# A change to a kernel

A Trainium2 kernel in raw Bass. Each change is traced through the code before it is run; then its result is given, and at the end why.

## The inputs

From the reference program:

~~~python
kernel_name = 'mk_vit_tower_d1_tok_img768_9ef5e4'
~~~

The reference program's inputs, by name, type and shape:

~~~text
x: float32 [4, 3, 224, 224]
L0_tok_p1_kqv_w: float32 [192, 27]
L0_tok_p1_kqv_b: float32 [192]
L0_tok_p1_proj_w: float32 [64, 64]
L0_tok_p1_proj_b: float32 [64]
L0_tok_p1_n1_g: float32 [27]
L0_tok_p1_n1_b: float32 [27]
L0_tok_p1_n2_g: float32 [64]
L0_tok_p1_n2_b: float32 [64]
L0_tok_p1_m1_w: float32 [64, 64]
L0_tok_p1_m1_b: float32 [64]
L0_tok_p1_m2_w: float32 [64, 64]
L0_tok_p1_m2_b: float32 [64]
L0_tok_p1_w: float32 [32, 64]
L0_tok_p2_kqv_w: float32 [192, 576]
L0_tok_p2_kqv_b: float32 [192]
L0_tok_p2_proj_w: float32 [64, 64]
L0_tok_p2_proj_b: float32 [64]
L0_tok_p2_n1_g: float32 [576]
L0_tok_p2_n1_b: float32 [576]
L0_tok_p2_n2_g: float32 [64]
L0_tok_p2_n2_b: float32 [64]
L0_tok_p2_m1_w: float32 [64, 64]
L0_tok_p2_m1_b: float32 [64]
L0_tok_p2_m2_w: float32 [64, 64]
L0_tok_p2_m2_b: float32 [64]
L0_tok_p2_w: float32 [32, 64]
L0_tok_proj_w: float32 [768, 576]
L0_tok_proj_b: float32 [768]
L0_attn_A: float32 [768, 16]
L0_attn_W_B: float32 [768, 16]
L0_attn_b_B: float32 [16]
L0_attn_W_C: float32 [768, 16]
L0_attn_b_C: float32 [16]
L0_attn_W_D: float32 [768, 1]
L0_attn_b_D: float32 [1]
L0_attn_p_Delta: float32 [768]
L0_ffn_enc_w: float32 [768, 64]
L0_ffn_enc_b: float32 [64]
L0_ffn_sw_w: float32 [64, 8]
L0_ffn_sw_b: float32 [8]
L0_ffn_w1: float32 [8, 768, 64]
L0_ffn_b1: float32 [8, 64]
L0_ffn_w2: float32 [8, 64, 768]
L0_ffn_b2: float32 [8, 768]
~~~

## The kernel

This version passes the check below. Parts that the changes do not touch are left out, as marked.

~~~python
from contextlib import ExitStack
import numpy as np
import concourse.bass as bass
from concourse import mybir
F32 = mybir.dt.float32
BF16 = mybir.dt.bfloat16
ALU = mybir.AluOpType
ACT = mybir.ActivationFunctionType
B = 4
IMG = 224
G = 4
F1 = 27
# ... lines 13 to 16 left out
T = 448
CH = 112
NCH = T // CH
U = 4
R1 = T // IMG
GROWS = IMG // G
# ... lines 23 to 31 left out
def after(eng, s, count):
    if count > 0:
        eng.wait_ge(s, count)
def valid(u):
    return 0 <= u < NU1
def performer1(nc, sem, x, w, c, t1):
    with ExitStack() as ctx:
        def sb(name, shape):
            return ctx.enter_context(nc.sbuf_tensor(name, shape, F32))
        ps = ctx.enter_context(nc.psum_tensor("ps1", [128, 8, 512], F32))
        def bank(k, n=T, rows=128):
            return ps[0:rows, k, 0:n]
        def pair(u):
# ... lines 45 to 49 left out
        ident = sb("ident", [128, 128])
# ... lines 51 to 154 left out
        s_st = [sem("p1_out_stored_even"), sem("p1_out_stored_odd")]
# ... lines 156 to 161 left out
        def _(sp):
# ... lines 163 to 165 left out
            for quad in range(NU1 // U):
                b, j = divmod(quad, J1)
                after(sp, s_cen, U * (quad - 1))
                for g in range(G):
                    for ch in range(3):
                        row = GROWS * g + j * (R1 * U)
# ... lines 172 to 176 left out
        def _(pool):
# ... lines 178 to 181 left out
            for u in range(NU1):
                b, s = divmod(u, BU1)
                pool.wait_ge(s_ob, u + 1)
                for p in range(2):
                    for gl_ in range(2):
                        row = 1 + GROWS * (2 * p + gl_) + R1 * s
                        dst = bass.AP(t1.tensor, b * (E * T1ROWS * IMG) + row * IMG, [[T1ROWS * IMG, E], [1, T]])
                        pool.dma_start(dst, ob[64 * gl_:64 * gl_ + 64, u % 2, p, :]).then_inc(s_st[u % 2], 16)
            pool.wait_ge(s_zst, 16)
            for par in range(2):
                pool.wait_ge(s_st[par], 64 * (NU1 // 2))
        @block.tensor
        def _(pe):
# ... lines 195 to 286 left out
            for n in range(SLOTS):
                m = n - LAG
                first = n >= BU1 and n % BU1 == 0 and n <= NU1
# ... lines 290 to 318 left out
        def _(act):
            fn = nc.scalar.activation
# ... lines 321 to 323 left out
            for n in range(SLOTS + 1):
                m = n - LAG
                if valid(m - 3):
# ... lines 327 to 329 left out
                    fn(ob[:, u % 2], pair_banks(u), ACT.Identity, bias=m2b[:, :]).then_inc(s_ob, 1)
                if n < NU1:
                    act.wait_ge(s_cen, n + 1)
                    fn(sq[:, n % 2, :], bank(0), ACT.Square).then_inc(s_sq, 1)
                    act.wait_ge(s_var, n + 1)
                    fn(rs[:, n % 2, :], bank(1), ACT.Ln, bias=eps1[:, :]).then_inc(s_ln, 1)
                    act.wait_ge(s_ln, n + 1)
                    fn(rs[:, n % 2, :], rs[:, n % 2, :], ACT.Exp, scale=-0.5).then_inc(s_rs, 1)
                if valid(m - 1):
                    u = m - 1
                    act.wait_ge(s_yc, u + 1)
                    fn(ycs[:, u % 2], pair_banks(u), ACT.Square).then_inc(s_ycs, 1)
                if valid(m - 2):
                    u = m - 2
                    act.wait_ge(s_gi, u + 1)
                    fn(gl[:, u % 2], gl[:, u % 2], ACT.Gelu, bias=m1bias[:, :]).then_inc(s_gl, 1)
                    act.preload_act_table_set(BOTH)
                if valid(m - 1):
                    u = m - 1
                    act.wait_ge(s_var2, u + 1)
                    fn(rs2[:, u % 2], pair_banks(u), ACT.Ln, bias=eps64[:, :]).then_inc(s_ln2, 1)
                    act.wait_ge(s_ln2, u + 1)
                    fn(rs2[:, u % 2], rs2[:, u % 2], ACT.Exp, scale=-0.5).then_inc(s_rs2, 1)
                if valid(m):
                    act.wait_ge(s_lq, m + 1)
                    fn(qp[:, m % 2, :], bank(4), ACT.Exp).then_inc(s_qp, 1)
                if n < NU1:
                    act.wait_ge(s_tok, n + 1)
                    fn(kp[:, n % 2].rearrange("p (k c) n -> p k c n", k=2), token_rows[:, :, :, 0:128],
                       ACT.Exp).then_inc(s_kp, 1)
        @block.vector
        def _(dve):
# ... lines 362 to 388 left out
            tt(m1bias[:, :], bank(7, 1), m1b[:, :], ALU.add).then_inc(s_prep, 1)
# ... lines 390 to 393 left out
            cp(wki[:, 128:256], ident[:, :]).then_inc(s_prep, 1)
# ... lines 395 to 400 left out
            for n in range(SLOTS):
                m = n - LAG
                first = n >= BU1 and n % BU1 == 0 and n <= NU1
                if n > BU1 and n % BU1 == 1 and n <= NU1 + 1:
                    matrix_three(n // BU1 - 1)
                if valid(m - 1):
                    u = m - 1
                    dve.wait_ge(s_d, u + 1)
                    ts(qpn[:, u % 3, :], bank(4), D_EPS, None, ALU.add).then_inc(s_de, 1)
# ... lines 410 to 446 left out
BP = BU // 2
NP = NU // 2
RV = BP + 6
RQ = RV // 2
LAST = NP + 2 + 2 * ((J2 + 1) // 2)
def quads_due(n, stages):
    for q in range(QUADS):
        b, j = divmod(q, J2)
        first = BP * (b + 1) + 2 + 2 * (j // 2 if b == B - 1 else j)
# ... lines 456 to 458 left out
def performer2(nc, sem, w, c, t1, t2):
    with ExitStack() as ctx:
        def sb(name, shape):
            return ctx.enter_context(nc.sbuf_tensor(name, shape, F32))
        ps = ctx.enter_context(nc.psum_tensor("ps2", [128, 8, 512], F32))
        def bank(k, n=T, rows=128):
            return ps[0:rows, k, 0:n]
# ... lines 466 to 471 left out
        ident = sb("ident2", [128, 128])
# ... lines 473 to 552 left out
        s_set = sem("p2_buffers_set")
# ... lines 554 to 561 left out
        s_st = sem("p2_statistics")
# ... lines 563 to 606 left out
        def _(sp):
# ... lines 608 to 631 left out
            sp.wait_ge(s_set, 3)
# ... lines 633 to 637 left out
            for own in half:
                sp.dma_start(wc[own, 1, :], wb[:, 2, :]).then_inc(s_wc, 16)
# ... lines 640 to 647 left out
        def _(pool):
            add = nc.gpsimd.tensor_tensor
            pool.memset(ob[0:64, 0, 0, 0:S2], 0.0).then_inc(s_zero, 1)
            pool.memset(xt[:, :, :, :], 0.0).then_inc(s_set, 1)
            pool.memset(x4[:, :, :, :], 0.0).then_inc(s_set, 1)
# ... lines 653 to 657 left out
            pool.sem_inc(s_set, 1)
            def sums(m, src, dst, s_dst, kind):
                a = src[:, :, 0:2 * S2].rearrange("p r (c two) -> p r c two", two=2)
                add(dst[:, m % 4], a[:, :, :, 0], a[:, :, :, 1], ALU.add).then_inc(s_c1, 1)
                pool.wait_ge(s_c1, 2 * m + kind + 1)
                a = src[:, :, 2:2 * S2 + 2].rearrange("p r (c two) -> p r c two", two=2)
                add(dst[:, m % 4], dst[:, m % 4], a[:, :, :, 0], ALU.add).then_inc(s_c2, 1)
                pool.wait_ge(s_c2, 2 * m + kind + 1)
                add(dst[0:64, m % 4, 0:TR2], dst[0:64, m % 4, 0:TR2], dst[0:64, m % 4, 1:TR2 + 1],
                    ALU.add).then_inc(s_dst, 1)
# ... lines 668 to 675 left out
        def _(pe):
# ... lines 677 to 705 left out
            def statistics(n):
# ... lines 707 to 715 left out
                last.then_inc(s_st, 1)
# ... lines 717 to 745 left out
            def logits(n):
                at = (half[1 - n % 2], half[n % 2])
# ... lines 748 to 756 left out
            def transposes(n):
                own = half[1 - n % 2]
# ... lines 759 to 789 left out
            def second(stage, q):
                b = q // J2
                at, u = 2 * q % RV, q % 2
# ... lines 793 to 800 left out
                if stage == 1:
                    pe.wait_ge(s_qn, q + 1)
                    from_q(q, ycw)
                    quadrants(q, c64bd, lambda p, r: vp[half[r], at + p, :], False).then_inc(s_yc, 1)
# ... lines 805 to 838 left out
        def _(act):
            fn = nc.scalar.activation
            def squares(m):
                if m < NU:
# ... lines 843 to 845 left out
                    fn(xs[:, m % 2], xt[:, m % 6], ACT.Square).then_inc(s_xs, 1)
            def features(n):
                b, i = divmod(n, BP)
                own, other = half[1 - n % 2], half[n % 2]
# ... lines 850 to 855 left out
                fn(kp[own, :], ps[own, 5, 0:T], ACT.Exp, bias=blq[own, n % 2:n % 2 + 1],
                   accum_out=ks[own, b % 2, i // 2:i // 2 + 1]).then_inc(s_kp, 1)
            def second(stage, q):
                u = q % 2
                if stage == 1:
                    act.wait_ge(s_ycb, q + 1)
                    after(act, s_v2, q - 1)
                    fn(ycs[:, u], yc[:, u], ACT.Square).then_inc(s_ycs, 1)
                if stage == 2:
                    act.wait_ge(s_v2, q + 1)
                    after(act, s_gi, q - 1)
                    fn(rs2[:, u], both(q), ACT.Ln, bias=eps64[:, :]).then_inc(s_l2, 1)
                    act.wait_ge(s_l2, q + 1)
                    fn(rs2[:, u], rs2[:, u], ACT.Exp, scale=-0.5).then_inc(s_r2, 1)
                if stage == 3:
                    act.wait_ge(s_gi, q + 1)
                    fn(gl[:, u], gl[:, u], ACT.Gelu, bias=m1bias[:, :]).then_inc(s_gl, 1)
# ... lines 873 to 878 left out
            for n in range(LAST):
                u = n % 2
                if n < NP:
                    act.wait_ge(s_st, n + 1)
                    after(act, s_va, n - 1)
                    fn(ms[:, u, :], bank(3), ACT.Square).then_inc(s_ms, 1)
                if 1 <= n <= NP:
                    features(n - 1)
                if n < NP:
                    act.wait_ge(s_va, n + 1)
                    after(act, s_vn, n - 1)
                    fn(rs[:, u, :], ms[:, u, :], ACT.Ln, bias=eps64[:, :]).then_inc(s_lv, 1)
                    act.wait_ge(s_lv, n + 1)
                    fn(rs[:, u, :], rs[:, u, :], ACT.Exp, scale=-0.5).then_inc(s_rs, 1)
# ... lines 893 to 895 left out
                if n < NP:
                    act.wait_ge(s_kqn, n + 1)
                    after(act, s_lg, n)
                    for o in range(2):
                        fn(kqs[:, o, :], kq[:, o, :], ACT.Square, bias=bkq2[:, o:o + 1]).then_inc(s_kqs, 1)
# ... lines 901 to 910 left out
        def _(dve):
# ... lines 912 to 917 left out
            tt(bkq[:, :], bank(2, 1), kqb[:, :], ALU.add).then_inc(s_pd, 1)
            tt(bv[:, :], bank(3, 1, 64), vb[:, :], ALU.add).then_inc(s_pd, 1)
            tt(wa[:, :, :], wa[:, :, :], ga[:, :].unsqueeze(2).to_broadcast([128, 3, 192]), ALU.mult).then_inc(s_pd, 1)
            tt(wb[:, :, :], wb[:, :, :], gb[:, :].unsqueeze(2).to_broadcast([64, 3, 192]), ALU.mult).then_inc(s_pd, 1)
            cp(prj[:, 64:128], bank(6, 64, 64)).then_inc(s_pd, 1)
            dve.wait_ge(s_pd, 2)
            tt(bvp[:, :], bv[:, :], pb[:, :], ALU.add).then_inc(s_pd, 1)
            cp(bvr[:, :], bv[:, :].to_broadcast([64, 128])).then_inc(s_pd, 1)
            dve.wait_ge(s_pd, 4)
            dve.wait_ge(s_pm, 2)
            tt(wa[:, :, :], wa[:, :, :], bank(4, 192).unsqueeze(1).to_broadcast([128, 3, 192]),
               ALU.subtract).then_inc(s_pd, 1)
            tt(wb[:, :, :], wb[:, :, :], bank(4, 192, 64).unsqueeze(1).to_broadcast([64, 3, 192]),
               ALU.subtract).then_inc(s_pd, 1)
            cp(bkq2[:, :], ps[:, 5:7, 0]).then_inc(s_pd, 1)
            cp(by[:, :], bank(0, 1)).then_inc(s_pd, 1)
            tt(bo[:, :], bank(2, 1), m2b[:, :], ALU.add).then_inc(s_pd, 1)
# ... lines 935 to 937 left out
            tt(m1bias[:, :], bank(7, 1), m1b[:, :], ALU.add).then_inc(s_pd, 1)
# ... lines 939 to 942 left out
            def operands(b):
                dve.wait_ge(s_kva, 2 * BP * (b + 1))
                after(dve, s_mp, b)
                cp(kvr[:, :, :], kvacc[:, b % 2, :].unsqueeze(1).to_broadcast([128, 4, 32])).then_inc(s_mw, 1)
# ... lines 947 to 950 left out
            def weights(b):
                dve.wait_ge(s_mp, b + 1)
                ts(kps[:, b % 2:b % 2 + 1], ps[:, 2, 128:129], 1.0 / M, None, ALU.mult).then_inc(s_kps, 1)
                for dst, lo, mask in ((ycw, 64, pm2s), (yw, 0, pm2)):
                    nc.vector.scalar_tensor_tensor(dst[:, b % 2], ps[:, 2, lo:lo + 64].unsqueeze(1)
                                                   .to_broadcast([128, 2, 64]), 1.0 / M, mask[:, :, :], ALU.mult,
# ... lines 957 to 959 left out
            def second(stage, q):
                u = q % 2
                if stage == 0:
                    dve.wait_ge(s_d, q + 1)
                    ts(dn[:, u, :], bank(quad_banks(q)), D_EPS, None, ALU.add).then_inc(s_de, 1)
# ... lines 965 to 968 left out
                if stage == 1:
# ... lines 970 to 972 left out
                    ts(yc[:, u], both(q), by[:, :], None, ALU.add).then_inc(s_ycb, 1)
# ... lines 974 to 978 left out
                if stage == 4:
                    at = 2 * q % RV
                    dve.wait_ge(s_o, q + 1)
                    after(dve, s_t2[u], 64 * (q // 2))
                    nc.vector.scalar_tensor_tensor(ob[:, u], both(q), bo[:, :], vp[:, at:at + 2, :], ALU.add,
                                                   ALU.add).then_inc(s_ob, 1)
            for n in range(LAST):
                u = n % 2
                image = n // BP - 1
                first = n > BP and n % BP == 1 and n <= NP + 1
                if first:
                    operands(image)
                if n < NP:
                    dve.wait_ge(s_ms, n + 1)
                    tt(ms[:, u, :], bank(4), ms[:, u, :], ALU.subtract).then_inc(s_va, 1)
                if first:
# ... lines 995 to 997 left out
                if n < NP:
# ... lines 999 to 1002 left out
                    tt(kq[:, :, :], ps[:, 0:2, 0:T], rs[:, u:u + 1, :].to_broadcast([128, 2, T]),
# ... lines 1004 to 1017 left out
                if 1 <= n <= NP:
                    b, r = divmod(n - 1, BP)
                    dve.wait_ge(s_kv, n)
                    after(dve, s_mw, 2 * (b - 1))
                    for g in range(2):
# ... lines 1023 to 1025 left out
                        else:
                            dve.wait_ge(s_kva, 2 * (n - 1))
                            tt(kvacc[half[g], b % 2, :], kvacc[half[g], b % 2, :], kv, ALU.add).then_inc(s_kva, 1)
# ... lines 1029 to 1031 left out
J3 = S3 // TR3
D = 768
DC = D // 128
N = 16
Q = N // 4
NX = 8
NR = 64
MT = NX * NR // 128
# ... lines 1040 to 1048 stand in the diff
            return ctx.enter_context(nc.sbuf_tensor(name, shape, dt))
# ... lines 1050 to 1055 stand in the diff
        eps = sb("eps3", [128, 1])
        e8 = sb("e8", [128, 1])
        cap = sb("cap", [128, 1])
        wpa = sb("wpa", [128, 3, D])
        wpb = sb("wpb", [128, 3 * D])
# ... lines 1061 to 1071 left out
        aa = sb("aa", [128, 4 * STEPS])
# ... lines 1073 to 1076 left out
        dg = sb("dg3", [128, 4 * STEPS, 32])
# ... lines 1078 to 1081 left out
        rs2 = sb("rs2t", [128, T])
        bcs = sb("bcs", [128, T])
        dl = sb("dl", [128, DC, T])
        mu = sb("mu", [128, 2, T])
        xr = sb("xr", [128, 2, 4, T])
# ... lines 1087 to 1093 stand in the diff
        m1 = sb("mx8", [CH, NCH])
        m2 = sb("my8", [CH, NCH])
        sm = sb("sm8", [CH, NCH])
        gm = sb("gm", [128, MT, T])
        ot = sb("ot", [CH, 2, D])
        ai, sel32, encb, wm = gm[:, 0, 0:4 * STEPS], gm[:, 1, 0:32], gm[:, 2, 0:CH], gm[:, 3, 0:6]
# ... lines 1100 to 1110 left out
        loads = [(ident[:, :], c["ident"]), (jm[:, :], c["jm768"]), (sel32[:, :], c["sel32"]),
# ... lines 1112 to 1114 left out
                 (bd[:, :], w["bd"]), (aa[:, :], w["aa"]), (enc[:, :, :], w["enc"]), (encb[up, :], w["encb"]),
# ... lines 1116 to 1118 left out
        s_set = sem("t_buffers_set")
# ... lines 1120 to 1128 left out
        s_xst = sem("t_h_stored")
# ... lines 1130 to 1133 left out
        s_lb = [sem(f"t_b_spread_{q}") for q in range(Q)]
        s_lc = [sem(f"t_c_spread_{q}") for q in range(Q)]
# ... lines 1136 to 1147 left out
        s_mx = sem("t_delta_capped")
        s_ea = sem("t_delta_exponential")
        s_l1 = sem("t_delta_logarithm")
        s_dl = sem("t_delta_written")
        s_a = sem("t_decay_written")
# ... lines 1153 to 1161 stand in the diff
        s_hm = sem("t_experts_in_product")
        s_he = sem("t_experts_in_written")
        s_gl = sem("t_experts_gelu")
        s_lgp = sem("t_route_logits_product")
        s_r = sem("t_route_steps")
# ... lines 1167 to 1185 left out
        def pair_bank(o):
            return BX if o % 2 == 0 else BS
        block = ctx.enter_context(nc.Block())
        @block.sync
        def _(sp):
            def load_x(i):
                b, s = divmod(i, J3)
# ... lines 1193 to 1204 left out
            def store_h(i):
                sp.wait_ge(s_hw, DC * (i + 1))
                store(h[:, i % 3], xd, i, s_xst, s_xr)
# ... lines 1208 to 1210 left out
            def store_bc(i):
                sp.wait_ge(s_bcs, 2 * (i + 1))
                for q in range(Q):
                    after(sp, s_lb[q], 16 * (i - 1))
                    after(sp, s_lc[q], 16 * (i - 1))
                sp.dma_start(bcd[i % 2, 0], bcs[br, :]).then_inc(s_bst, 16)
                sp.dma_start(bcd[i % 2, 1], bcs[cr, :]).then_inc(s_bst, 16)
            def spread(i, dc):
                if i == UNITS:
                    return
                if dc == 0:
                    sp.wait_ge(s_xst, 64 * (i + 1))
                    sp.wait_ge(s_dst, 64 * (i + 1))
                read = STEPS * i + Q * (dc - 1)
                at = ((i % 2) * DC + dc) * (128 * T)
                src = [[4 * T, 32], [0, 4], [1, 4 * T]]
                after(sp, s_v, read)
                sp.dma_start(xr[:, dc % 2, :, :].rearrange("p i t -> p (i t)"),
                             bass.AP(xd.tensor, at, src)).then_inc(s_xr[dc % 2], 16)
                after(sp, s_a, 4 * read)
                sp.dma_start(dr[:, dc % 2, :, :].rearrange("p i t -> p (i t)"),
                             bass.AP(dd.tensor, at, src)).then_inc(s_dr[dc % 2], 16)
# ... lines 1233 to 1235 left out
            def spread_b(i, q):
                if i < UNITS:
                    sp.wait_ge(s_bst, 32 * (i + 1))
                    after(sp, s_v, STEPS * (i - 1) + STEPS - Q + q + 1)
# ... lines 1240 to 1251 stand in the diff
            sp.wait_ge(s_w1c, 16)
            load_x(1)
            store_h(0)
            store_bc(0)
            for q in range(Q):
# ... lines 1257 to 1260 left out
            for i in range(UNITS):
                for k in range(STEPS):
                    if k % 4 == 0 and k < STEPS - 4:
# ... lines 1264 to 1271 left out
                    if k == 10 and i + 2 < UNITS:
# ... lines 1273 to 1276 left out
                    if k == 12 and i + 1 < UNITS:
                        store_h(i + 1)
                    if k == 17 and i + 1 < UNITS:
                        store_bc(i + 1)
                    if k == 19 and i + 1 < UNITS:
# ... lines 1282 to 1288 left out
            sp.wait_ge(s_o, 2 * NCH * (UNITS - 1))
            sp.dma_start(w1, w1c).then_inc(s_wv, 16)
            sp.wait_ge(s_hm, MT * UNITS)
            sp.dma_start(w2, w["w2"]).then_inc(s_wv, 16)
        @block.gpsimd
        def _(pool):
            tt = nc.gpsimd.tensor_tensor
            def weigh_in(i, k):
                dc, q = divmod(k, Q)
                if dc == 0:
                    pool.wait_ge(s_lb[q], 16 * (i + 1))
                if q == 0:
# ... lines 1301 to 1317 stand in the diff
            pool.wait_ge(s_w, 16 * len(loads))
            pool.wait_ge(s_pd, 1)
            tt(dg[:, :, :], sel32[:, :].unsqueeze(1).to_broadcast([128, 4 * STEPS, 32]),
               ai[:, :].unsqueeze(2).to_broadcast([128, 4 * STEPS, 32]), ALU.mult).then_inc(s_dgm, 1)
            for i in range(UNITS):
                for k in range(STEPS):
# ... lines 1324 to 1326 left out
                    elif i >= 1:
                        weigh_out(i - 1, STEPS - 2 + k)
            for k in range(STEPS - 2, STEPS):
                weigh_out(UNITS - 1, k)
        @block.tensor
        def _(pe):
# ... lines 1333 to 1347 left out
            def front(i, k):
                if P_PJ <= k < P_PJ + DC:
# ... lines 1350 to 1356 left out
                    taps(bank(BF), lambda j: wpa[:, j, cols], lambda j: wpj[:, j, cols])
                if k == P_MU:
                    pe.wait_ge(s_hw, DC * (i + 1))
                    taps(ps[few, BF, 0:T], lambda j: wma[:, j, :], lambda j: wmb[:, j, :])
                if k == P_VAR[0]:
                    pe.wait_ge(s_mu, i + 1)
                    squares_sum(i, 0, bank(BF), range(0, 3))
                if k == P_VAR[1]:
                    squares_sum(i, 0, bank(BF), range(3, DC))
                if k == P_Z:
                    pe.wait_ge(s_ln[0], i + 1)
                    over_chunks(bank(BF), lambda dc: wz[:, dc, :], i).then_inc(s_z, 1)
                if k == P_BC:
                    after(pe, s_he, MT * (i - 1))
                    over_chunks(ps[0:48, BS, 0:T], lambda dc: wbc[:, dc, :], i).then_inc(s_bc, 1)
            def step(i, k):
# ... lines 1373 to 1384 stand in the diff
                    pe.wait_ge(s_bcs, 2 * min(i + 2, UNITS))
                    squares_sum(i, 1, bank(BS), range(0, 3))
                if k == P_MEAN:
                    pe.wait_ge(s_hy, DC * (i + 1))
                    over_chunks(bank(BX), lambda dc: jm[:, :], i).then_inc(s_mean, 1)
                if k == P_SQ[1]:
                    squares_sum(i, 1, bank(BS), range(3, DC))
                if k == P_ENC:
                    pe.wait_ge(s_ms, i + 1)
                    over_chunks(ps[up, BX, 0:T], lambda dc: enc[:, dc, :], i).then_inc(s_en, 1)
                if P_IN <= k < P_IN + MT:
# ... lines 1396 to 1401 left out
                    over_chunks(bank(BS), lambda dc: w1[:, dc, 128 * m:128 * m + 128], i).then_inc(s_hm, 1)
                if k == P_LOG:
                    pe.wait_ge(s_xe, i + 1)
                    for ch in range(NCH):
                        at = NX * ch
                        last = mm(ps[0:CH, BX, at:at + NX], xe[:, ch * CH:ch * CH + CH], sw, start=True, stop=True)
                    last.then_inc(s_lgp, 1)
                if k == P_TURN:
                    pe.wait_ge(s_r, ROUTE * (i + 1))
                    for ch in range(NCH):
                        last = mm(ps[few, BX, ch * CH:ch * CH + CH], eq[:, ch, :], ident[0:CH, 0:CH],
                                  start=True, stop=True)
                    last.then_inc(s_tr, 1)
                for m in range(MT):
# ... lines 1416 to 1419 left out
                    if m == 1:
                        pe.wait_ge(s_bcs, 2 * min(i + 3, UNITS))
# ... lines 1422 to 1425 left out
                for o in range(2 * NCH):
                    if P_OUT[o] != k:
                        continue
                    ch, half = divmod(o, 2)
# ... lines 1430 to 1439 left out
                    for j in range(DC // 2):
                        last = mm(into[:, 128 * j:128 * j + 128], h[:, i % 3, half * (DC // 2) + j, cs],
                                  ident[:, :], start=False, stop=(j == DC // 2 - 1))
# ... lines 1443 to 1445 left out
            mm(bank(BF, DC), jm[:, :], pbias[:, :], start=True, stop=True).then_inc(s_pm, 1)
            mm(ps[0:CH, YB, 0:NX], encb[up, :], sw, start=True, stop=True).then_inc(s_pm, 1)
            for dc in range(DC):
                last = mm(bank(BX, NR), jm[:, :], enc[:, dc, :], start=(dc == 0), stop=(dc == DC - 1))
            last.then_inc(s_pm, 1)
            pe.wait_ge(s_wv, 16)
            for dc in range(DC):
                last = mm(bank(BS, NX * NR), jm[:, :], w1[:, dc, :], start=(dc == 0), stop=(dc == DC - 1))
# ... lines 1454 to 1456 left out
            for k in range(STEPS):
                front(0, k)
            for i in range(UNITS + 1):
                for k in range(TAIL if i == UNITS else STEPS):
                    if i < UNITS:
                        step(i, k)
                    if i >= 2 and k + STEPS < TAIL:
                        mlp(i - 2, k + STEPS)
                    if i >= 1:
                        mlp(i - 1, k)
                    if i + 1 < UNITS:
                        front(i + 1, k)
        @block.scalar
        def _(act):
            fn = nc.scalar.activation
            def squares(i, ln, chunks):
                for dc in chunks:
                    if ln == 0:
                        act.wait_ge(s_hw, DC * i + dc + 1)
                    else:
                        act.wait_ge(s_hy, DC * i + dc + 1)
                    if dc >= 3:
                        act.wait_ge(s_var[ln], DC * i + dc - 2)
                    fn(sq[:, dc % 3, :], h[:, i % 3, dc, :], ACT.Square).then_inc(s_sq[ln], 1)
            def front(i, k):
                dc = k - A_HW
                if 0 <= dc < DC:
# ... lines 1484 to 1486 left out
                    fn(h[:, i % 3, dc, :], bank(BF), ACT.Identity, bias=pbias[:, dc:dc + 1]).then_inc(s_hw, 1)
                if k == A_MU:
                    act.wait_ge(s_pj, (DC + 1) * (i + 1))
                    fn(means(i), ps[few, BF, 0:T], ACT.Identity, bias=mub[few, :]).then_inc(s_mu, 1)
# ... lines 1491 to 1495 left out
                if k == A_RS:
                    act.wait_ge(s_var[0], DC * (i + 1))
                    after(act, s_bcs, 2 * i)
                    fn(rs1[:, :], bank(BF), ACT.Ln, bias=eps[:, :]).then_inc(s_ln[0], 1)
                    act.wait_ge(s_ln[0], i + 1)
                    fn(rs1[:, :], rs1[:, :], ACT.Exp, scale=-0.5).then_inc(s_rs[0], 1)
                for half in range(2):
                    if k == A_MX[half]:
                        act.wait_ge(s_zs, i + 1)
                        after(act, s_dst, 64 * i)
                        for dc in range(3 * half, 3 * half + 3):
                            fn(dl[:, dc, :], bank(BF), ACT.Relu, scale=-1.0, bias=pc[:, dc:dc + 1]).then_inc(s_mx, 1)
                for half in range(2):
                    if k == A_SP[half]:
                        part = dl[:, 3 * half:3 * half + 3, :]
                        act.wait_ge(s_mx, DC * i + 3 * half + 3)
                        fn(part, part, ACT.Exp, scale=-1.0, bias=cap[:, :]).then_inc(s_ea, 1)
                        act.wait_ge(s_ea, 2 * i + half + 1)
# ... lines 1514 to 1529 stand in the diff
                if k == A_SQ2[0]:
                    after(act, s_var[0], DC * min(i + 2, UNITS))
                    squares(i, 1, range(0, 3))
                if k == A_SQ2[1]:
                    squares(i, 1, range(3, DC))
                if k == A_MS:
                    act.wait_ge(s_mean, i + 1)
                    fn(rs2[:, :], bank(BX), ACT.Square).then_inc(s_ms, 1)
                if k == A_RS2:
                    act.wait_ge(s_vr, i + 1)
                    fn(rs2[:, :], bank(BS), ACT.Ln, bias=eps[:, :]).then_inc(s_ln[1], 1)
                    act.wait_ge(s_ln[1], i + 1)
                    fn(rs2[:, :], rs2[:, :], ACT.Exp, scale=-0.5).then_inc(s_rs[1], 1)
                if k == A_EX:
                    act.wait_ge(s_r, ROUTE * i + 3)
                    fn(ex[:, :, :], ps[0:CH, BX, 0:NCH * NX].rearrange("p (h e) -> p h e", e=NX),
                       ACT.Exp).then_inc(s_rx, 1)
                if k == A_GL:
                    for m in range(MT):
                        act.wait_ge(s_he, MT * i + m + 1)
                        fn(gm[:, m, :], gm[:, m, :], ACT.Gelu, bias=b1[:, m:m + 1]).then_inc(s_gl, 1)
                    act.preload_act_table_set(BOTH)
                for o in range(2 * NCH):
                    if A_OUT[o] != k:
                        continue
                    ch, half = divmod(o, 2)
# ... lines 1556 to 1558 left out
                    fn(ot[:, ch % 2, half * (D // 2):(half + 1) * (D // 2)], ps[0:CH, pair_bank(o), 0:D // 2],
                       ACT.Copy).then_inc(s_oa, 1)
                    if half == 1:
                        act.wait_ge(s_oa, 2 * NCH * i + o + 1)
                        dst = bass.AP(out.tensor, b * (L * D) + s * (T * D) + ch * CH * D, [[D, CH], [1, D]])
                        act.dma_start(dst, ot[:, ch % 2, :]).then_inc(s_out[ch % 2], 16)
# ... lines 1565 to 1576 stand in the diff
                    elif i < UNITS and k > 0:
                        keep_states(i, k - 1)
                    if i >= 2 and k + STEPS < TAIL:
                        mlp(i - 2, k + STEPS)
                    if i >= 1:
                        mlp(i - 1, k)
                    if i + 1 < UNITS:
                        front(i + 1, k)
            for k in range(2):
                act.wait_ge(s_out[k], 32 * UNITS)
        @block.vector
        def _(dve):
# ... lines 1589 to 1591 left out
            stt = nc.vector.scalar_tensor_tensor
            def over(a2):
                return a2.unsqueeze(2).to_broadcast([CH, NCH, NX])
            def front(i, k):
                if k == V_Z:
                    dve.wait_ge(s_rs[0], i + 1)
                    dve.wait_ge(s_z, i + 1)
                    tt(bank(BF), bank(BF), rs1[:, :], ALU.mult).then_inc(s_zs, 1)
                if k == V_BC:
# ... lines 1601 to 1603 left out
                    rows = ps[0:48, BS, 0:T]
                    tt(rows, rows, rs1[0:48, :], ALU.mult).then_inc(s_bn, 1)
                    dve.wait_ge(s_bn, i + 1)
                    stt(bcs[br, :], ps[br, BS, 0:T], bbc[br, :], rs1[br, :], ALU.add, ALU.mult).then_inc(s_bcs, 1)
                    ts(bcs[cr, :], ps[cr, BS, 0:T], bbc[cr, :], None, ALU.add).then_inc(s_bcs, 1)
                for half in range(2):
                    if k == V_DL[half]:
                        dve.wait_ge(s_mx, DC * (i + 1))
                        dve.wait_ge(s_l1, 2 * i + half + 1)
                        for dc in range(3 * half, 3 * half + 3):
                            stt(dl[:, dc, :], bank(BF), pd[:, dc:dc + 1], dl[:, dc, :], ALU.add,
                                ALU.max).then_inc(s_dl, 1)
            def weigh(i, k, g):
# ... lines 1617 to 1648 stand in the diff
                    dve.wait_ge(s_var[1], DC * (i + 1))
                    tt(bank(BS), bank(BS), rs2[:, :], ALU.subtract).then_inc(s_vr, 1)
                if k == V_ENC:
                    dve.wait_ge(s_rs[1], i + 1)
                    dve.wait_ge(s_en, i + 1)
                    after(dve, s_lgp, i)
                    tt(xe, ps[up, BX, 0:T], rs2[up, :], ALU.mult).then_inc(s_xe, 1)
                if V_IN <= k < V_IN + MT:
# ... lines 1657 to 1660 left out
                    tt(gm[:, m, :], bank(BS), rs2[:, :], ALU.mult).then_inc(s_he, 1)
                lg = ps[0:CH, BX, 0:NCH * NX].rearrange("p (h e) -> p h e", e=NX)
                hit = ps[0:CH, BX, NCH * NX:2 * NCH * NX].rearrange("p (h e) -> p h e", e=NX)
                if k == V_LOG:
                    dve.wait_ge(s_lgp, i + 1)
                    tt(lg, lg, swb[:, :, :], ALU.add).then_inc(s_r, 1)
# ... lines 1667 to 1669 left out
                    tt(lg, lg, over(m1[:, :]), ALU.subtract).then_inc(s_r, 1)
                if k == V_EQ:
                    dve.wait_ge(s_r, ROUTE * i + 3)
                    dve.wait_ge(s_rx, i + 1)
                    stt(hit, lg, 0.0, desc[:, :, :], ALU.is_equal, ALU.mult).then_inc(s_r, 1)
# ... lines 1675 to 1683 left out
                if k == V_OH:
# ... lines 1685 to 1687 left out
                    tt(oh8, ps[few, BX, 0:T], means(i), ALU.add).then_inc(s_oh, 1)
# ... lines 1689 to 1694 left out
            dve.sem_inc(s_in, 1)
            dve.wait_ge(s_w, 16 * len(loads))
            nc.vector.reciprocal(ai[:, :], aa[:, :]).then_inc(s_pd, 1)
            ts(pd[:, :], pd[:, :], bd[:, :], None, ALU.add).then_inc(s_pd, 1)
            dve.wait_ge(s_pd, 2)
# ... lines 1700 to 1706 stand in the diff
            dve.wait_ge(s_pd, 7)
            tt(wpa[:, :, :], wpa[:, :, :], wma[:, :, NX:NX + 1].to_broadcast([128, 3, D]), ALU.subtract).then_inc(s_pd, 1)
            tt(wpj, wpj, wmb[:, :, NX:NX + 1].to_broadcast([64, 3, D]), ALU.subtract).then_inc(s_pd, 1)
            dve.wait_ge(s_pm, 1)
            nc.vector.reduce_sum(pm[:, :], bank(BF, DC), mybir.AxisListType.X).then_inc(s_pd, 1)
            dve.wait_ge(s_pd, 10)
            ts(pbias[:, :], pbias[:, :], pm[:, :], None, ALU.subtract).then_inc(s_pd, 1)
            tt(mub[:, :], pm[:, :], e8[:, :], ALU.mult).then_inc(s_pd, 1)
            dve.wait_ge(s_pm, 2)
            for ch in range(NCH):
                last = tt(swb[:, ch, :], swb[:, ch, :], ps[0:CH, YB, 0:NX], ALU.add)
            last.then_inc(s_pd, 1)
            dve.wait_ge(s_pm, 3)
            tt(enc[:, :, :], enc[:, :, :], bank(BX, NR).unsqueeze(1).to_broadcast([128, DC, NR]),
               ALU.subtract).then_inc(s_pd, 1)
            dve.wait_ge(s_pm, 4)
            for half in range(2):
                own = slice(3 * half, 3 * half + 3)
                tt(w1[:, own, :], w1[:, own, :], bank(BS, NX * NR).unsqueeze(1).to_broadcast([128, 3, NX * NR]),
                   ALU.subtract).then_inc(s_pd, 1)
            for k in range(STEPS):
                front(0, k)
            for i in range(UNITS + 1):
# ... lines 1730 to 1741 stand in the diff
                        mlp(i - 1, k)
                    if i + 1 < UNITS:
                        front(i + 1, k)
def build(nc, w, c, out):
    t1 = nc.dram_tensor("tokens1", (B, E, T1ROWS, IMG), F32, kind="Internal").ap()
# ... lines 1747 to 1756 left out
        def sem(name):
            sems.append(nc.alloc_semaphore(name))
            return sems[-1]
# ... lines 1760 to 1762 left out
def shape_constants():
    f = np.float32
    c = {}
    c["ident"] = np.eye(128, dtype=f)
# ... lines 1767 to 1805 left out
def layouts(a):
# ... lines 1807 to 1855 left out
    w["aa"] = s["A"].reshape(DC, 4, 32, Q, 4).transpose(2, 4, 0, 3, 1).reshape(128, 4 * STEPS)
# ... lines 1857 to 1879 left out
~~~

## The check

Each version is built for the chip and then run in the instruction-level simulator with its race detector on. The run must end, and the outputs must be finite and agree with the reference within bounds. A version can fail by a data race, a semaphore race, a deadlock, NaN or inf, wrong values, a read of memory that it has not written, or a refusal by the build. The simulator fills memory that was never written with NaN and refuses most reads of bytes that still belong to an earlier tile. The race detector takes semaphore waits and drains, with what follows from them, as order. Queue order serves between TensorE's matmuls and transposes, except in the row-tile case below; on another engine it does not order a compute instruction's write after an earlier compute instruction's read, whatever the distance. It also counts as data races, when nothing orders them, two engines on one PSUM bank and 32-partition quadrant, reads included; two matmuls from different row tiles of one tiling mode into one bank and quadrant; and two Pool instructions in which different Q7 cores both read or both write the same 16 partitions, the cores being counted from each operand's start partition. A wait on an engine's compute instruction covers its earlier compute instructions. Most reads of SBUF or PSUM bytes last written under another tensor's name are refused, padding included.

## Change 1, to the kernel above

~~~diff
--- before.py
+++ after.py
@@ -1040,9 +1040,15 @@
 STEPS = Q * DC
 UNITS = B * J3
 RING = 6
-YB, BS, BX, BF = 3, 5, 6, 7
+AR, YB, BS, BX, BF = 4, 4, 5, 6, 7
+OWN = (5, 13, 21)
 FEW = NX + 1
 CAP = 30.0
+def others(n):
+    i, k = divmod(n, STEPS)
+    return i * (STEPS - len(OWN)) + sum(j not in OWN for j in range(k + 1))
+def owned(n):
+    return n + 1 - others(n)
 def tail(nc, sem, w, c, t2, w1c, xd, dd, bcd, out):
     with ExitStack() as ctx:
         def sb(name, shape, dt=F32):
@@ -1050,6 +1056,13 @@
         ps = ctx.enter_context(nc.psum_tensor("ps3", [128, 8, 512], F32))
         def bank(k, n=T, rows=slice(0, 128)):
             return ps[rows, k, 0:n]
+        flat = ps[:, :, :].rearrange("p k n -> p (k n)")
+        def decay(g):
+            at = g // 2 * 1024 + g % 2 * (T + 1)
+            return flat[:, at + 1:at + T + 1]
+        def decays(pair):
+            row = flat[:, 1024 * pair:1024 * pair + 2 * T + 2]
+            return row.rearrange("p (g t) -> p g t", g=2)[:, :, 1:T + 1]
         ident = sb("ident3", [128, 128])
         jm = sb("jm768", [128, 128])
         desc = sb("desc", [CH, NCH, NX])
@@ -1087,7 +1100,7 @@
         dr = sb("dr", [128, 2, 4, T])
         bt = sb("bt", [128, Q, T])
         ct = sb("ct", [128, Q, T])
-        v = sb("v3", [128, RING, 4, T])
+        v = sb("v3", [128, RING, 4, T + 1])
         st = sb("st3", [128, 4 * STEPS])
         ex = sb("ex", [CH, NCH, NX])
         eq = sb("eq", [CH, NCH, FEW])
@@ -1153,9 +1166,14 @@
         s_v = sem("t_v_written")
         s_wt = sem("t_v_weighted")
         s_sc = sem("t_states_scanned")
+        s_s0 = sem("t_first_states_set")
+        s_sp = sem("t_own_states_scanned")
+        s_cv = sem("t_own_states_times_c")
+        s_sv = sem("t_own_last_states_kept")
         s_st = sem("t_last_states_kept")
         s_cm = sem("t_states_times_c")
         s_ns = sem("t_states_summed")
+        s_hs = sem("t_h_added")
         s_hy = sem("t_h_updated")
         s_en = sem("t_encoded")
         s_xe = sem("t_encoding_written")
@@ -1240,12 +1258,16 @@
                     spread_row(bt[:, q, :], i, 0, q).then_inc(s_lb[q], 16)
             def spread_c(i, q):
                 if i < UNITS:
-                    after(sp, s_cm, STEPS * (i - 1) + STEPS - Q + q + 1)
+                    for own in (True, False):
+                        k = max((k for k in range(q, STEPS, Q) if (k in OWN) == own), default=None)
+                        if i >= 1 and k is not None:
+                            n = STEPS * (i - 1) + k
+                            sp.wait_ge(s_cv if own else s_cm, 2 * owned(n) if own else others(n))
                     spread_row(ct[:, q, :], i, 1, q).then_inc(s_lc[q], 16)
             for dst, src in loads:
                 sp.dma_start(dst, src).then_inc(s_w, 16)
             sp.dma_start(w1, w["w1"]).then_inc(s_wv, 16)
-            sp.wait_ge(s_set, 1)
+            sp.wait_ge(s_set, 6)
             load_x(0)
             sp.wait_ge(s_pd, 16)
             sp.dma_start(w1c, w1).then_inc(s_w1c, 16)
@@ -1301,17 +1323,20 @@
                     pool.wait_ge(s_xr[dc % 2], 16 * ((DC // 2) * i + dc // 2 + 1))
                 n = STEPS * i + k
                 after(pool, s_ns, n + 1 - RING)
-                tt(v[:, n % RING], xr[:, dc % 2], bt[:, q:q + 1, :].to_broadcast([128, 4, T]),
+                tt(v[:, n % RING, :, 1:T + 1], xr[:, dc % 2], bt[:, q:q + 1, :].to_broadcast([128, 4, T]),
                    ALU.mult).then_inc(s_v, 1)
             def weigh_out(i, k):
                 dc, q = divmod(k, Q)
                 if dc == 0:
                     pool.wait_ge(s_lc[q], 16 * (i + 1))
+                if k in OWN:
+                    return
                 n = STEPS * i + k
-                pool.wait_ge(s_st, n + 1)
-                tt(v[:, n % RING], v[:, n % RING], ct[:, q:q + 1, :].to_broadcast([128, 4, T]),
+                pool.wait_ge(s_st, others(n))
+                tt(v[:, n % RING, :, 1:T + 1], v[:, n % RING, :, 1:T + 1], ct[:, q:q + 1, :].to_broadcast([128, 4, T]),
                    ALU.mult).then_inc(s_cm, 1)
             pool.memset(x3[:, :, :], 0.0).then_inc(s_set, 1)
+            pool.memset(st[:, :], 0.0).then_inc(s_set, 1)
             pool.memset(eq[:, :, :], 0.0).then_inc(s_set, 1)
             pool.memset(wma[:, :, :], 0.0).then_inc(s_set, 1)
             pool.memset(wmb[:, :, :], 0.0).then_inc(s_set, 1)
@@ -1373,12 +1398,17 @@
                 dc, q = divmod(k, Q)
                 n = STEPS * i + k
                 if q == 0:
-                    after(pe, s_hy, DC * i + dc - 1)
-                pe.wait_ge(s_cm, n + 1)
+                    after(pe, s_hy, DC * i + dc)
+                if k in OWN:
+                    pe.wait_ge(s_cv, 2 * owned(n))
+                else:
+                    pe.wait_ge(s_cm, others(n))
                 for g in range(4):
-                    last = mm(ps[32 * g:32 * g + 32, YB + dc % 2, 0:T], dg[:, 4 * k + g, :], v[:, n % RING, g, :],
-                              start=(q == 0), stop=(q == Q - 1))
+                    last = mm(ps[32 * g:32 * g + 32, YB, 0:T], dg[:, 4 * k + g, :], v[:, n % RING, g, 1:T + 1],
+                              start=(q == 0), stop=False)
                 last.then_inc(s_ns, 1)
+                if q == Q - 1:
+                    mm(bank(YB), ident[:, :], h[:, i % 3, dc, :], start=False, stop=True).then_inc(s_hs, 1)
             def mlp(i, k):
                 if k == P_SQ[0]:
                     after(pe, s_oa, 2 * NCH * i)
@@ -1514,16 +1544,42 @@
                         fn(part, part, ACT.Ln, bias=1.0).then_inc(s_l1, 1)
             def keep_states(i, k):
                 n = STEPS * i + k
-                act.wait_ge(s_sc, 4 * n + 4)
-                fn(st[:, 4 * k:4 * k + 4], v[:, n % RING, :, T - 1], ACT.Copy).then_inc(s_st, 1)
+                if k in OWN:
+                    return
+                act.wait_ge(s_sc, 2 * others(n))
+                fn(st[:, 4 * k:4 * k + 4], v[:, n % RING, :, T], ACT.Copy).then_inc(s_st, 1)
+            def start_states(i, k):
+                n = STEPS * i + k
+                if k in OWN:
+                    return
+                after(act, s_ns, n + 1 - RING)
+                if i >= 1:
+                    act.wait_ge(s_st, others(n - STEPS))
+                fn(v[:, n % RING, :, 0], st[:, 4 * k:4 * k + 4], ACT.Copy,
+                   scale=0.0 if i % J3 == 0 else 1.0).then_inc(s_s0, 1)
+            def free_pair(n, pair):
+                i, k = divmod(n, STEPS)
+                if k in OWN:
+                    act.wait_ge(s_cv, 2 * owned(n) + pair - 1)
+                    at = 4 * k + 2 * pair
+                    fn(st[:, at:at + 2], decays(pair)[:, :, T - 1], ACT.Copy).then_inc(s_sv, 1)
+                    act.wait_ge(s_sv, 2 * owned(n) + pair - 1)
+                else:
+                    act.wait_ge(s_sc, 2 * others(n) + pair - 1)
+            def add_to_h(i, dc):
+                act.wait_ge(s_hs, DC * i + dc + 1)
+                if dc == 0:
+                    act.wait_ge(s_xst, 64 * (i + 1))
+                fn(h[:, i % 3, dc, :], bank(YB), ACT.Copy).then_inc(s_hy, 1)
             def step(i, k):
                 dc, q = divmod(k, Q)
                 n = STEPS * i + k
                 if q == 0:
                     act.wait_ge(s_dr[dc % 2], 16 * ((DC // 2) * i + dc // 2 + 1))
                 for g in range(4):
-                    after(act, s_sc, 4 * n + g - 2)
-                    fn(bank((4 * n + g) % 3), dr[:, dc % 2, g, :], ACT.Exp,
+                    if g % 2 == 0 and n > 0:
+                        free_pair(n - 1, g // 2)
+                    fn(decay(g), dr[:, dc % 2, g, :], ACT.Exp,
                        scale=aa[:, 4 * k + g:4 * k + g + 1]).then_inc(s_a, 1)
             def mlp(i, k):
                 b, s = divmod(i, J3)
@@ -1565,12 +1621,18 @@
             act.sem_inc(s_in, 1)
             act.wait_ge(s_w, 16 * len(loads))
             act.wait_ge(s_pd, 16)
+            act.wait_ge(s_set, 6)
             act.preload_act_table_set(BOTH)
             for k in range(STEPS):
                 front(0, k)
             for i in range(UNITS + 1):
                 for k in range(TAIL if i == UNITS else STEPS):
+                    if i >= 1 and k == 3:
+                        add_to_h(i - 1, DC - 1)
+                    if i < UNITS and k >= 7 and k % 4 == 3:
+                        add_to_h(i, k // 4 - 1)
                     if i < UNITS:
+                        start_states(i, k)
                         step(i, k)
                     if i >= 1 and k == 0:
                         keep_states(i - 1, STEPS - 1)
@@ -1617,32 +1679,40 @@
                 n = STEPS * i + k
                 if g == 0:
                     dve.wait_ge(s_v, n + 1)
-                dve.wait_ge(s_a, 4 * n + g + 1)
-                stt(v[:, n % RING, g, :], bank((4 * n + g) % 3), aa[:, 4 * k + g:4 * k + g + 1], v[:, n % RING, g, :],
-                    ALU.subtract, ALU.mult).then_inc(s_wt, 1)
-            def scan(i, k, g):
+                dve.wait_ge(s_a, 4 * n + g // 2 * 2 + 2)
+                row = v[:, n % RING, g, 1:T + 1]
+                stt(row, decay(g), aa[:, 4 * k + g:4 * k + g + 1], row, ALU.subtract, ALU.mult).then_inc(s_wt, 1)
+            def scan(i, k, pair):
+                n = STEPS * i + k
+                row = v[:, n % RING, 2 * pair:2 * pair + 2, :].rearrange("p g t -> p (g t)")
+                if pair == 0:
+                    dve.wait_ge(s_s0, others(n))
+                dve.wait_ge(s_wt, 4 * n + 2 * pair + 2)
+                nc.vector.tensor_tensor_scan(row, flat[:, 1024 * pair:1024 * pair + 2 * T + 2], row, 0.0, ALU.mult,
+                                             ALU.add).then_inc(s_sc, 1)
+            def own_scan(i, k, pair):
                 n = STEPS * i + k
                 first = i % J3 == 0
-                if g == 0 and not first:
-                    dve.wait_ge(s_st, n + 1 - STEPS)
-                dve.wait_ge(s_wt, 4 * n + g + 1)
-                nc.vector.tensor_tensor_scan(v[:, n % RING, g, :], bank((4 * n + g) % 3), v[:, n % RING, g, :],
-                                             0.0 if first else st[:, 4 * k + g:4 * k + g + 1], ALU.mult,
-                                             ALU.add).then_inc(s_sc, 1)
+                if not first:
+                    dve.wait_ge(s_sv, 2 * owned(n - STEPS) + pair - 1)
+                for g in range(2 * pair, 2 * pair + 2):
+                    dve.wait_ge(s_wt, 4 * n + g + 1)
+                    nc.vector.tensor_tensor_scan(decay(g), decay(g), v[:, n % RING, g, 1:T + 1],
+                                                 0.0 if first else st[:, 4 * k + g:4 * k + g + 1], ALU.mult,
+                                                 ALU.add).then_inc(s_sp, 1)
+                if k // Q == 0 and pair == 0:
+                    dve.wait_ge(s_lc[k % Q], 16 * (i + 1))
+                dve.wait_ge(s_sp, 4 * owned(n) + 2 * pair - 2)
+                tt(v[:, n % RING, 2 * pair:2 * pair + 2, 1:T + 1], decays(pair),
+                   ct[:, k % Q:k % Q + 1, :].to_broadcast([128, 2, T]), ALU.mult).then_inc(s_cv, 1)
             def step(i, k):
-                for g in range(4):
-                    weigh(i, k, g)
-                    if g > 0:
-                        scan(i, k, g - 1)
-                    elif k > 0:
-                        scan(i, k - 1, 3)
-                    elif i > 0:
-                        scan(i - 1, STEPS - 1, 3)
-            def add_to_h(i, dc):
-                dve.wait_ge(s_ns, STEPS * i + Q * (dc + 1))
-                if dc == 0:
-                    dve.wait_ge(s_xst, 64 * (i + 1))
-                tt(h[:, i % 3, dc, :], h[:, i % 3, dc, :], bank(YB + dc % 2), ALU.add).then_inc(s_hy, 1)
+                for pair in range(2):
+                    weigh(i, k, 2 * pair)
+                    weigh(i, k, 2 * pair + 1)
+                    if k in OWN:
+                        own_scan(i, k, pair)
+                    else:
+                        scan(i, k, pair)
             def mlp(i, k):
                 if k == V_VAR:
                     dve.wait_ge(s_ms, i + 1)
@@ -1700,7 +1770,8 @@
             ts(pc[:, :], pd[:, :], -1.0, CAP, ALU.mult, ALU.add).then_inc(s_pd, 1)
             nc.vector.reduce_sum(wm[:, 0:3], wpa[:, :, :], mybir.AxisListType.X).then_inc(s_pd, 1)
             nc.vector.reduce_sum(wm[0:64, 3:6], wpj, mybir.AxisListType.X).then_inc(s_pd, 1)
-            dve.wait_ge(s_set, 4)
+            nc.vector.memset(ps[:, 0:AR, :], 0.0).then_inc(s_set, 1)
+            dve.wait_ge(s_set, 6)
             dve.wait_ge(s_pd, 5)
             ts(wma[:, :, NX], wm[:, 0:3], 1.0 / D, None, ALU.mult).then_inc(s_pd, 1)
             ts(wmb[:, :, NX], wm[0:64, 3:6], 1.0 / D, None, ALU.mult).then_inc(s_pd, 1)
@@ -1730,12 +1801,6 @@
                 for k in range(TAIL if i == UNITS else STEPS):
                     if i < UNITS:
                         step(i, k)
-                    elif k == 0:
-                        scan(UNITS - 1, STEPS - 1, 3)
-                    if i >= 1 and k == 3:
-                        add_to_h(i - 1, DC - 1)
-                    if i < UNITS and k >= 7 and k % 4 == 3:
-                        add_to_h(i, k // 4 - 1)
                     if i >= 2 and k + STEPS < TAIL:
                         mlp(i - 2, k + STEPS)
                     if i >= 1:
~~~

### Trace

1. The hunks in order.
 - Constants: YB becomes bank 4 only. AR=4, OWN=(5,13,21), and others/owned are inclusive counts.
 - PSUM views decay and decays, cut from flat, cover banks 0-3. v grows to T+1 columns, 96 bytes per partition.
 - New semaphores: s_s0, s_sp, s_cv, s_sv, s_hs.
 - SP: spread_c waits on s_cv and s_cm; s_set 6.
 - Pool: weigh_in and weigh_out are shifted one column, own steps are skipped, and st is memset.
 - PE: one YB bank, and an identity matmul of h.
 - ACT: keep_states, start_states, free_pair, add_to_h, new decay targets and a set wait.
 - DVE: paired scan, own_scan, PSUM memset; add_to_h leaves.

2. PSUM geometry. decay(0) is columns 1..448 and decay(1) is 450..897, both in banks 0-1. Pair 1 starts at 1024, in banks 2-3. `flat[:, 1024 * pair:1024 * pair + 2 * T + 2]` covers 898 columns, matching two v rows of 449. Columns 0 and 449 are never written by Exp, so they keep the zeros of `memset(ps[:, 0:AR, :], 0.0)`. A zero decay makes the scan state equal to v column 0, so both states restart properly. The matmul limit of one bank does not concern ACT or DVE operands.

3. Who writes v column 0? `start_states` writes all four from st before DVE's `wait_ge(s_s0, others(n))`. For n=0 that is 1. At unit 0, st comes from the Pool memset, behind ACT's `wait_ge(s_set, 6)`. At i=1,k=0 the wait is s_st ≥ others(0)=1. A first unit multiplies a finite st by scale 0.0. Own slots leave column 0 unread.

4. s_set. Pool increments five times (x3, st, eq, wma, wmb) and DVE once, total 6, and every printed waiter asks for 6. No printed waiter can meet an intermediate mix. Does this cycle? SP issues the loads before its wait. DVE needs s_w and its own s_pd before the memset, while Pool's memsets wait on nothing. The chain runs forward.

5. Decay reuse. For non-own n, scan pair p brings s_sc to 2*others(n)+p-1, exactly what free_pair asks. At n=1, pair 0 waits for 1 and pair 1 for 2. DVE's weigh waits `4 * n + g // 2 * 2 + 2`, so both Exps of a pair have finished before DVE touches those banks. ACT and DVE thus never share a bank: ACT fills pair 0 of n+1 while DVE holds pair 1 of n.

6. Own step, first at n=5: others=5, owned=1. own_scan waits s_wt 21,22, then writes decay in place; the DVE write has 4-byte dtype and only one PSUM tensor input. s_sp reaches 2, and the wait is 4*1+0-2=2; pair 1 waits 4. The product raises s_cv to 1, then 2. At n=6 free_pair(5,0) waits s_cv 1, copies the last states, and waits s_sv 1 before Exp overwrites; pair 1 uses 2 and 2. At n=29, owned(5)=1 and own_scan waits s_sv 1 for pair 0, 2 for pair 1. The last step has k=23, not own, so no final `free_pair` copy is needed.

7. ct on DVE. `if k // Q == 0 and pair == 0` is never true for 5, 13, 21, whose k//Q is 1, 3, 5. Is the read of ct[1] unordered? Pool's weigh_out(i,1) waits s_lc[1]. The printed `weigh_out(i - 1, STEPS - 2 + k)` arm shows a lag of two, so that wait precedes weigh_in(i,5), whose s_v DVE awaits. The load is therefore ordered before the product. Reloading is guarded: q=1 waits s_cv through k=21 and s_cm through k=17; other q have no own step.

8. v hazards. weigh_in and start_states both wait s_ns ≥ n-5, so PE has finished slot n-6; they write disjoint columns. Pool's weigh_out waits s_st, after ACT read column T. Own products wait s_sp, after the scans read v. PE waits s_cm or s_cv accordingly. At n=6, others=6 with the own step excluded, equal to Pool's six products.

9. st hazards. ACT's write follows DVE's scan, which waited s_s0 after ACT read st. Own initial values are read before s_cv, and free_pair writes after it. Closed.

10. h and bank 4. PE starts each quadrant at q=0, accumulates four steps, then adds ident times h with start=False. The Trainium skill's PSUM page says a started group sets its quadrant and column bits, so the full-width matmul adds in all four quadrants. Is h complete? The earlier front(i) waits `s_hw` at P_MU on PE. ACT copies after s_hs, and PE reopens the bank after s_hy ≥ DC*i+dc. ACT's older Square reads of h pass through s_sq to PE and back by s_hs. s_xst guards the store at dc 0. The prologue's swb read of bank 4 precedes DVE's steps, on which PE's first step depends.

11. Possible deadlock from the single bank: PE step(i,4) waits on ACT's add_to_h(i,0) at k=7. That needs PE step(i,3), Pool's weigh_out(3) at its iteration 5, and keep_states(3) at ACT iteration 4, all earlier. Step(i,0) waits for ACT's k=3, which needs step(i-1,23), already issued; Pool's weigh_out(23) follows weigh_in(i,1), and v slots need only n-6. The ring does not close a cycle.

12. PE now trails ACT by up to three iterations at multiples of four. An ACT consumer of a front or mlp matmul placed closer than that would cycle. The P_ and A_ values are left out, so this stays open. No printed line shows such a pair; PE already depended on ACT's following iteration through keep_states.

13. The 96 bytes of growth is small. Exp and Copy operands are fp32 and legal in PSUM; Pool touches only SBUF.

14. Every printed count closes. The riskiest new access is DVE's ct read without its own effective wait, closed by Pool's s_lc wait ahead of weigh_in's s_v. The remaining risk is the hidden schedule against the tighter s_hy wait, which would hang. The forecast is a pass.

Verdict before the run: it passes the check (chance of passing: 69 in 100).

### Result

The version passed the check. It also gave the right result on a Trainium2 chip.

## Why change 1 passed

A near version failed with a data race:

~~~text
PsumBankConflict: PSUM bank conflict (core 0): DVE READ(ps3) and the earlier Activation WRITE(ps3) both use PSUM bank 0, partitions 0-31, and nothing orders them: the earlier instruction is Activation instruction #1764 and engine DVE is only synchronized with Activation instructions through #1763.
Prior Instruction I-36739 : ACT Activation out=[dt.float32@ps3_set+450:[[4096, 128], [1, 448]]] in=[dt.float32@dr_set+448:[[3584, 128], [1, 448]], 0, dt.float32@aa_set+1:[[96, 128], [1, 1]], 0] func=ActivationFunctionType.Exp  update:S[t_decay_written]++1
[cut]
~~~

From that version to this one:

~~~diff
--- before.py
+++ after.py
@@ -1628,11 +1628,11 @@
             for i in range(UNITS + 1):
                 for k in range(TAIL if i == UNITS else STEPS):
+                    if i >= 1 and k == 3:
+                        add_to_h(i - 1, DC - 1)
+                    if i < UNITS and k >= 7 and k % 4 == 3:
+                        add_to_h(i, k // 4 - 1)
                     if i < UNITS:
                         start_states(i, k)
                         step(i, k)
-                    if i >= 1 and k == 1:
-                        add_to_h(i - 1, DC - 1)
-                    if i < UNITS and k >= 5 and k % 4 == 1:
-                        add_to_h(i, (k - 5) // 4)
                     if i >= 1 and k == 0:
                         keep_states(i - 1, STEPS - 1)
@@ -1680,5 +1680,5 @@
                 if g == 0:
                     dve.wait_ge(s_v, n + 1)
-                dve.wait_ge(s_a, 4 * n + g + 1)
+                dve.wait_ge(s_a, 4 * n + g // 2 * 2 + 2)
                 row = v[:, n % RING, g, 1:T + 1]
                 stt(row, decay(g), aa[:, 4 * k + g:4 * k + g + 1], row, ALU.subtract, ALU.mult).then_inc(s_wt, 1)
~~~

The likeliest break was the bank that a pair shares. `at = g // 2 * 1024 + g % 2 * (T + 1)` puts `decay(0)` in columns 1 to 448, all in bank 0, and `decay(1)` in columns 450 to 897. With 512 columns to a bank, columns 450 to 511 also lie in bank 0, although the bytes are disjoint.

The line that keeps this right is `dve.wait_ge(s_a, 4 * n + g // 2 * 2 + 2)`: for n = 0 and g = 0 it asks for 2, so both Exps of the pair have finished before DVE touches the bank. The near version asked `4 * n + g + 1`, which is 1. Its message names the ACT Exp writing `ps3_set+450` with `aa_set+1`, hence g = 1 of a k = 0 step. DVE was synchronized through instruction #1763 only, one short of #1764; the DVE read is likely the `stt` of `weigh` on `decay(0)`.

The rule stands in the stated check and in the Trainium skill's PSUM page: two engines may not use one bank and quadrant at once, even at different addresses. In the other direction, `free_pair` holds ACT back until DVE has left the pair.

The trace in hindsight. Step 5 decided the case: it recounted the s_a wait and found that both Exps of a pair end before DVE enters their banks, which is the exact order the near version lacked. Step 2 gave the column ranges; columns 450 to 511 are the shared part of bank 0. Step 14 ranked the ct read as riskiest, while the near run broke at the bank that step 5 had closed.

Step 12 left the hidden P_ and A_ schedule open; the run ended, so that possible cycle is settled for the simulator, and the correct chip run shows no hang there. Step 7 partly rested on the left-out Pool loop, its lag of two inferred from a printed arm; the pass shows no race there.

To carry over. When PSUM rows are packed at a stride that is not a multiple of the 512-column bank, list the banks of each row and check that every wait covers all reads and writes by another engine to a shared bank, not only those to the same bytes.
